# A change to a kernel

A Trainium2 kernel in raw Bass. Each change is traced through the code before it is run; then its result is given, and at the end why.

## The inputs

From the reference program:

~~~python
kernel_name = 'mk_dlrm_tower_d1_rec_r8_0ae9fb'
~~~

The reference program's inputs, by name, type and shape:

~~~text
dense_ctx: float32 [1024, 16]
ids: int32 [1024, 39]
tbl_0: float32 [12500, 16]
tbl_1: float32 [12500, 16]
tbl_2: float32 [1000, 16]
tbl_3: float32 [1000, 16]
tbl_4: float32 [12500, 16]
tbl_5: float32 [1250, 16]
tbl_6: float32 [125000, 16]
tbl_7: float32 [1250, 16]
tbl_8: float32 [1250, 16]
tbl_9: float32 [12500, 16]
tbl_10: float32 [1250, 16]
tbl_11: float32 [125000, 16]
tbl_12: float32 [125000, 16]
tbl_13: float32 [1000, 16]
tbl_14: float32 [12500, 16]
tbl_15: float32 [1250, 16]
tbl_16: float32 [1000, 16]
tbl_17: float32 [12500, 16]
tbl_18: float32 [1000, 16]
tbl_19: float32 [1250, 16]
tbl_20: float32 [12500, 16]
tbl_21: float32 [125000, 16]
tbl_22: float32 [1000, 16]
tbl_23: float32 [1000, 16]
tbl_24: float32 [125000, 16]
tbl_25: float32 [1250, 16]
tbl_26: float32 [125000, 16]
tbl_27: float32 [125000, 16]
tbl_28: float32 [1000, 16]
tbl_29: float32 [12500, 16]
tbl_30: float32 [12500, 16]
tbl_31: float32 [12500, 16]
tbl_32: float32 [1000, 16]
tbl_33: float32 [125000, 16]
tbl_34: float32 [12500, 16]
tbl_35: float32 [1000, 16]
tbl_36: float32 [12500, 16]
tbl_37: float32 [12500, 16]
tbl_38: float32 [12500, 16]
W_top1: float32 [400, 512]
b_top1: float32 [512]
W_top2: float32 [512, 256]
b_top2: float32 [256]
W_top3: float32 [256, 1]
L0_rec_W0: float32 [128, 1521]
L0_rec_b0: float32 [128]
L0_rec_W1: float32 [128, 4992]
L0_rec_b1: float32 [128]
L0_rec_W2: float32 [128, 4992]
L0_rec_b2: float32 [128]
~~~

## The kernel

This version passes the check below.

~~~python
import concourse.bass as bass
from concourse import mybir
from contextlib import ExitStack
FIELDS, D, H = 39, 16, 128
P = 128
TABLES = FIELDS
def build_tower(nc, dense_ctx, ids, tables, W_top1, b_top1, W_top2, b_top2, W_top3, W0, b0, W1, b1, W2, b2, out):
    f32, f32r, i32 = mybir.dt.float32, mybir.dt.float32r, mybir.dt.int32
    ALU = mybir.AluOpType
    ACT = mybir.ActivationFunctionType
    AX = mybir.AxisListType
    BATCH = ids.shape[0]
    CHUNKS = BATCH // P
    COLS = D * P
    HALF = COLS // 2
    SHIFTS = FIELDS // 2 + 1
    PER_TILE = P // FIELDS
    PAIR_TILES = -(-SHIFTS // PER_TILE)
    SHIFTS_OF = [min(PER_TILE, SHIFTS - PER_TILE * t) for t in range(PAIR_TILES)]
    ROWS_OF = [n * FIELDS for n in SHIFTS_OF]
    FIRST_SLOTS = 4
    BANK = 512
    GROUP = BANK // H
    GROUPS = -(-FIELDS // GROUP)
    TILES = 2 * PAIR_TILES
    TILE = [(half, t) for half in range(2) for t in range(PAIR_TILES)]
    SLOT_BEFORE = [16 * sum(SHIFTS_OF[TILE[k][1]] for k in range(i % 2, i, 2)) for i in range(TILES + 2)]
    RING = 4
    SAMPLES_PER_G = P // D
    G_GROUPS = P // SAMPLES_PER_G
    GCOLS = FIELDS + 1
    M1, M2 = W_top1.shape[1], W_top2.shape[1]
    DENSE = dense_ctx.shape[1]
    ACT_GROUPS = [(1, 3, 5, 7, 9) if 8 <= d <= 13 else (1, 3, 6, 8) for d in range(D)]
    WIDTH = [min(GROUP, FIELDS - GROUP * g) for g in range(GROUPS)]
    ACT_BEFORE = [[sum(WIDTH[h] for h in range(g) if h in ACT_GROUPS[d]) for g in range(GROUPS + 1)]
                  for d in range(D)]
    DVE_BEFORE = [[sum(WIDTH[:g]) - ACT_BEFORE[d][g] for g in range(GROUPS + 1)] for d in range(D)]
    TERMS = [ACT_BEFORE[d][GROUPS] + 2 for d in range(D)]
    FOLDS = {21: (21, 11, 6, 3), 18: (18, 9, 5, 3)}
    def scaled(c, d, g):
        if d < 0:
            c, d = c - 1, d + D
        return (sum(len(a) for a in ACT_GROUPS) * c + sum(len(a) for a in ACT_GROUPS[:d])
                + sum(h <= g for h in ACT_GROUPS[d]))
    def summed(c, d, fields):
        if d < 0:
            c, d = c - 1, d + D
        return sum(v[GROUPS] for v in DVE_BEFORE) * c + sum(v[GROUPS] for v in DVE_BEFORE[:d]) + fields
    TWO_AT = (6, 9)
    Z2_SLICES, Z2_FROM, Z2_AT_ONCE = (0, 1, 2), 4, 2
    XB_SLICES, XB_AT = (0, 1), 6
    DENSE_SLICE = 2
    H1_SLICE, H1_AT = 3, (6, 7, 8, 9)
    H2_SLICE = 4
    Y_SLICE, Y_AT = 5, 7
    MOVE_SLICE = 5
    X0T_SLICES = (6, 7)
    G_FIRST = 8
    TILES_MADE = {0: [7], 1: [8, 9], 2: [None, 10], 3: [11], 4: [12], 5: [13],
                  8: [None, 0], 9: [1], 10: [2], 11: [3], 12: [4, 5], 13: [None, 6]}
    L0_AT = ((2, 4), (7, 8))
    X1_HI_AT = {1: (6, 7), 0: (15, 2)}
    X1_LO_AT = {1: (7, 1), 0: (15, 4)}
    Z0_AT = {1: (7, 6), 0: (15, 7)}
    MID, MOVE_MID, HI_MID = 3, 2, (5, 9)
    MADE_MID, LO_MID, BLOCK_MID = (1, 6), ((0, 9), (1, 3)), (2, 5)
    GATHERS = (3, 4, 4, 3, 0, 0, 3, 3, 2, 2, 2, 2, 2, 2, 3, 4)
    INDEX_SLICE = 6
    LATE = sum(GATHERS[:INDEX_SLICE])
    assert sum(GATHERS) == FIELDS
    LO_MID_FIRST = ((1, 2), (1, 7))
    X2_WRITES = {13: 0, 3: 1, 6: 2}
    X2_LAST_AFTER = 9
    X2_SLOTS = 8
    QUARTERS = 4
    ctx = ExitStack()
    with ctx:
        def sb(name, shape, dt=f32):
            return ctx.enter_context(nc.sbuf_tensor(name, shape, dt))
        def sem(name):
            return ctx.enter_context(nc.semaphore(name))
        w1_hi = sb("w1_hi", [P, FIELDS * H], f32r)
        w1_lo = sb("w1_lo", [P, FIELDS * H], f32r)
        w2_t = sb("w2_t", [P, FIELDS * H])
        v_hi = sb("v_hi", [PER_TILE * FIELDS, PAIR_TILES, H], f32r)
        v_lo = sb("v_lo", [PER_TILE * FIELDS, PAIR_TILES, H], f32r)
        wtop1 = sb("wtop1", [P, 4, M1])
        wtop2 = sb("wtop2", [P, M1 // P, M2])
        wtop3 = sb("wtop3", [P, M2 // P])
        btop1 = sb("btop1", [P, M1 // P])
        btop2 = sb("btop2", [P, M2 // P])
        b0_col = sb("b0_col", [P, 1])
        b2_col = sb("b2_col", [P, 1])
        b0_sum = sb("b0_sum", [P, 1])
        b2_sum = sb("b2_sum", [P, 1])
        b1_rows = sb("b1_rows", [P, H])
        ident = sb("ident", [P, P])
        own = sb("own", [P, SAMPLES_PER_G])
        ids_sb = sb("ids_sb", [P, CHUNKS, FIELDS], i32)
        idx = sb("idx", [P, FIELDS], i32)
        e_in = sb("e_in", [P, FIELDS, D])
        e_mid = sb("e_mid", [P, 2 * FIELDS, D])
        e_cur = sb("e_cur", [P, FIELDS, D])
        x0_t = sb("x0_t", [2 * FIELDS, COLS])
        x0_rep = sb("x0_rep", [PER_TILE * FIELDS, HALF])
        pairs = sb("pairs", [PER_TILE * FIELDS, 2, HALF])
        pairs_hi = sb("pairs_hi", [PER_TILE * FIELDS, 2, HALF], f32r)
        pairs_lo = sb("pairs_lo", [PER_TILE * FIELDS, 2, HALF], f32r)
        x1_hi = sb("x1_hi", [P, COLS], f32r)
        x1_lo = sb("x1_lo", [P, COLS], f32r)
        terms = sb("terms", [P, 2, max(TERMS), H])
        x2_s = sb("x2_s", [P, X2_SLOTS, H])
        x2_r = sb("x2_r", [P, G_GROUPS, H])
        xb = [sb(f"xb{i}", [P, G_GROUPS, FIELDS]) for i in range(2)]
        blocks = sb("blocks", [P, 2, SAMPLES_PER_G, GCOLS])
        g_t = sb("g_t", [P, GCOLS, P])
        z0_part = sb("z0_part", [P, P])
        z0_new = sb("z0_new", [P, P])
        z0_old = sb("z0_old", [P, P])
        dense_raw = sb("dense_raw", [P, DENSE])
        y_sb = sb("y_sb", [P, CHUNKS])
        z2_sb = g_t[:, 0, :]
        dense_t = g_t[0:DENSE, 1, :]
        h2_sb = g_t[:, 2:2 + M2 // P, :]
        h1_sb = g_t[:, 4:4 + M1 // P, :]
        w12_raw = g_t[:, :, :].rearrange("p j b -> p (j b)")[:, 0:FIELDS * H]
        w0_raw = x2_r[:, :, :].rearrange("p g h -> p (g h)")[:, 0:FIELDS * FIELDS]
        more_pairs = x2_r[:, :, :].rearrange("p (s g) h -> p s (g h)", s=2)[0:PER_TILE * FIELDS, :, :]
        v_raw = x2_s[:, :, :].rearrange("p d h -> p (d h)")[:, 0:SHIFTS * FIELDS]
        ring = ctx.enter_context(nc.psum_tensor("ring", [P, RING, BANK], f32))
        l0_ps = ctx.enter_context(nc.psum_tensor("l0_ps", [P, HALF], f32))
        side = ctx.enter_context(nc.psum_tensor("side", [P, 2, BANK], f32))
        def pair_slot(chunk, i):
            if isinstance(chunk, int) and chunk == 0 and i < PAIR_TILES:
                s = i % FIRST_SLOTS
                count = sum(16 * SHIFTS_OF[k] for k in range(s, i + 1, FIRST_SLOTS))
                return pairs[:, s, :] if s < 2 else more_pairs[:, s - 2, :], pair_in[s], count
            s = i % 2
            return (pairs[:, s, :], pair_in[s],
                    loads(chunk, s) + SLOT_BEFORE[i] + 16 * SHIFTS_OF[TILE[i][1]])
        def loads(chunk, s):
            elsewhere = sum(16 * SHIFTS_OF[i] for i in range(PAIR_TILES) if i % 2 == s and i % FIRST_SLOTS >= 2)
            return SLOT_BEFORE[TILES + s] * chunk - elsewhere
        y_dram = out.rearrange("(c p) o -> p (c o)", p=P)
        x2_dram = nc.dram_tensor("x2_scratch", [D, P, H], f32, kind="Internal").ap()
        w0_in, w1_in, w2_in, ids_in, dense_in, small_in, top_in = (
            sem(n) for n in ("w0_in", "w1_in", "w2_in", "ids_in", "dense_in", "small_in", "top_in"))
        consts_made, zeroed, own_made = sem("consts_made"), sem("zeroed"), sem("own_made")
        bias_sums, v_made = sem("bias_sums"), sem("v_made")
        setup_ps, setup_hi, setup_lo = sem("setup_ps"), sem("setup_hi"), sem("setup_lo")
        idx_ready, gathered, e_cur_ready, e_mid_ready, xb_moved = (
            sem("idx_ready"), sem("gathered"), sem("e_cur_ready"), sem("e_mid_ready"), sem("xb_moved"))
        x0t_ps, x0t_ready, xb_ps, xb_ready = sem("x0t_ps"), sem("x0t_ready"), sem("xb_ps"), sem("xb_ready")
        rep_in = sem("rep_in")
        pair_in = [sem(f"pair_in{s}") for s in range(FIRST_SLOTS)]
        pair_made, pair_hi, pair_lo, pair_used = sem("pair_made"), sem("pair_hi"), sem("pair_lo"), sem("pair_used")
        x1_hi_ready, x1_lo_ready, z0_summed, z0_ready, z0_kept = (
            sem("x1_hi_ready"), sem("x1_lo_ready"), sem("z0_summed"), sem("z0_ready"), sem("z0_kept"))
        y_group, act_group, dve_unit = sem("y_group"), sem("act_group"), sem("dve_unit")
        folded, x2_done = sem("folded"), sem("x2_done")
        x2_out = [sem(f"x2_out{i}") for i in range(2)]
        x2_in = sem("x2_in")
        dense_ps, dense_ready = sem("dense_ps"), sem("dense_ready")
        block_made, g_ps, g_ready = sem("block_made"), sem("g_ps"), sem("g_ready")
        z2_ps, z2_ready, h1_ps, h1_ready, h2_ps, h2_ready, y_ps, y_ready, y_out = (
            sem(n) for n in ("z2_ps", "z2_ready", "h1_ps", "h1_ready", "h2_ps", "h2_ready", "y_ps", "y_ready",
                             "y_out"))
        block = ctx.enter_context(nc.Block())
        def after(eng, semaphore, count):
            if not isinstance(count, int) or count > 0:
                eng.wait_ge(semaphore, count)
        def steps(eng, step):
            step(-1, layer1=False, following=True, previous=False, mlp=False, gathers=True)
            step(0, layer1=True, following=True, previous=False, mlp=False, gathers=True)
            step(1, layer1=True, following=True, previous=True, mlp=False, gathers=True)
            with eng.Fori(2, CHUNKS - 2) as c:
                step(c, layer1=True, following=True, previous=True, mlp=True, gathers=True)
            step(CHUNKS - 2, layer1=True, following=True, previous=True, mlp=True, gathers=False)
            step(CHUNKS - 1, layer1=True, following=False, previous=True, mlp=True, gathers=False)
            step(CHUNKS, layer1=False, following=False, previous=True, mlp=True, gathers=False)
            step(CHUNKS + 1, layer1=False, following=False, previous=False, mlp=True, gathers=False)
        def tiles_made(c, d, layer1, following):
            if d < D // 2:
                return [(c, i) for i in TILES_MADE.get(d, ())] if layer1 else []
            return [(c + 1, i) for i in TILES_MADE.get(d, ())] if following else []
        def halves(c, layer1, following):
            return [(1, c)] * layer1 + [(0, c + 1)] * following
        SETUP_W1, SETUP_W2 = GROUPS, GROUPS
        SETUP_V = -(-PAIR_TILES // 4)
        SETUP = SETUP_V + SETUP_W1 + SETUP_W2
        @block.sync
        def _(sp):
            sp.dma_start(ids_sb[:, :, :], ids.rearrange("(c p) f -> p c f", p=P)).then_inc(ids_in, 16)
            sp.dma_start(w0_raw, W0).then_inc(w0_in, 16)
            sp.dma_start(w12_raw, W1).then_inc(w1_in, 16)
            col = lambda a: a.rearrange("(p o) -> p o", o=1)
            sp.dma_start(b0_col[:, :], col(b0)).then_inc(small_in, 16)
            sp.dma_start(b2_col[:, :], col(b2)).then_inc(small_in, 16)
            sp.dma_start(b1_rows[:, :], b1.rearrange("(o h) -> o h", o=1).to_broadcast([P, H])).then_inc(small_in, 16)
            sp.dma_start(wtop1[:, 0:3, :], W_top1[0:3 * P, :].rearrange("(t p) m -> p t m", p=P)).then_inc(top_in, 16)
            sp.dma_start(wtop1[0:DENSE, 3, :], W_top1[3 * P:, :]).then_inc(top_in, 16)
            sp.dma_start(wtop2[:, :, :], W_top2.rearrange("(t p) m -> p t m", p=P)).then_inc(top_in, 16)
            with nc.allow_non_contiguous_dma(reason="a few hundred words onto the partitions"):
                sp.dma_start(wtop3[:, :], W_top3.rearrange("(t p) o -> p (t o)", p=P)).then_inc(top_in, 16)
                sp.dma_start(btop1[:, :], b_top1.rearrange("(t p) -> p t", p=P)).then_inc(top_in, 16)
                sp.dma_start(btop2[:, :], b_top2.rearrange("(t p) -> p t", p=P)).then_inc(top_in, 16)
            sp.wait_ge(setup_ps, SETUP - SETUP_W2)
            sp.dma_start(w12_raw, W2).then_inc(w2_in, 16)
            def step(c, layer1, following, previous, mlp, gathers):
                def pair_tile(chunk, i):
                    half, t = TILE[i]
                    products, loaded, _ = pair_slot(chunk, i)
                    if isinstance(chunk, int) and chunk == 0 and i < PAIR_TILES:
                        after(sp, pair_lo, i - FIRST_SLOTS + 1)
                        after(sp, v_made, 1)
                    else:
                        after(sp, pair_lo, TILES * chunk + i - 1)
                    for n in range(SHIFTS_OF[t]):
                        s = PER_TILE * t + n
                        sp.dma_start(products[n * FIELDS:(n + 1) * FIELDS, :],
                                     x0_t[s:s + FIELDS, half * HALF:(half + 1) * HALF]).then_inc(loaded, 16)
                def rep(chunk, half):
                    after(sp, x0t_ready, 4 * chunk + 2 * half + 2)
                    after(sp, pair_made, PAIR_TILES * (2 * chunk + half))
                    for n in range(PER_TILE):
                        sp.dma_start(x0_rep[n * FIELDS:(n + 1) * FIELDS, :],
                                     x0_t[0:FIELDS, half * HALF:(half + 1) * HALF]).then_inc(rep_in, 16)
                def x2_write(chunk, q):
                    n = D // QUARTERS
                    after(sp, x2_done, D * chunk + n * (q + 1))
                    after(sp, x2_in, 16 * chunk)
                    x = n * q % X2_SLOTS
                    sp.dma_start(x2_dram[n * q:n * (q + 1), :, :].rearrange("d b h -> b d h"),
                                 x2_s[:, x:x + n, :]).then_inc(x2_out[q % 2], 16)
                def x2_back():
                    x2_write(c - 1, QUARTERS - 1)
                    for i in range(2):
                        after(sp, x2_out[i], 32 * c)
                    after(sp, g_ps, G_GROUPS * (c - 1))
                    sp.dma_start(x2_r[:, :, :],
                                 x2_dram.rearrange("d (b g) h -> (d b) g h", g=G_GROUPS)
                                 ).then_inc(x2_in, 16)
                if mlp:
                    after(sp, dense_ps, c - 2)
                    sp.dma_start(dense_raw[:, :], dense_ctx[bass.ds((c - 2) * P, P), :]).then_inc(dense_in, 16)
                if previous and not layer1:
                    x2_back()
                for half, chunk in ((1, c), (0, c + 1)):
                    if not (layer1 if half == 1 else following):
                        continue
                    rep(chunk, half)
                    for i in range(PAIR_TILES * half, PAIR_TILES * (half + 1)):
                        pair_tile(chunk, i)
                        if previous and i == X2_LAST_AFTER:
                            x2_back()
                        if layer1 and following and i in X2_WRITES:
                            x2_write(c, X2_WRITES[i])
                if layer1 and not following:
                    for q in range(QUARTERS - 1):
                        x2_write(c, q)
            steps(sp, step)
            for c0, c1 in ((0, CHUNKS - 1), (CHUNKS - 1, CHUNKS)):
                sp.wait_ge(y_ready, c1)
                with nc.allow_non_contiguous_dma(reason="a thousand words off the partitions"):
                    sp.dma_start(y_dram[:, c0:c1], y_sb[:, c0:c1]).then_inc(y_out, 16)
            sp.wait_ge(y_out, 32)
            for i in range(2):
                sp.wait_ge(x2_out[i], 32 * CHUNKS)
        @block.gpsimd
        def _(pool):
            def gather(chunk, f):
                nc.gpsimd.indirect_dma_start(
                    e_in[:, f, :], None, tables[f], bass.IndirectOffsetOnAxis(ap=idx[:, f:f + 1], axis=0)
                ).then_inc(gathered, 16)
            pool.wait_ge(ids_in, 16)
            nc.gpsimd.tensor_copy(idx[:, :], ids_sb[:, 0, :]).then_inc(idx_ready, 1)
            nc.gpsimd.memset(ident[:, :], 0.0).then_inc(zeroed, 1)
            pool.wait_ge(zeroed, 1)
            nc.gpsimd.affine_select(out=ident[:, :], in_=ident[:, :], compare_op=ALU.not_equal, fill=1.0, base=0,
                                    pattern=[[-1, P]], channel_multiplier=1).then_inc(consts_made, 1)
            pool.wait_ge(idx_ready, 1)
            for f in range(FIELDS):
                gather(0, f)
            def step(c, layer1, following, previous, mlp, gathers):
                def next_index():
                    pool.wait_ge(gathered, 16 * FIELDS * (c + 2))
                    nc.gpsimd.tensor_copy(idx[:, :], ids_sb[:, c + 2, :]).then_inc(idx_ready, 1)
                if not layer1:
                    if gathers:
                        next_index()
                        pool.wait_ge(idx_ready, c + 3)
                        pool.wait_ge(e_mid_ready, c + 2)
                        for f in range(FIELDS - LATE):
                            gather(c + 2, f)
                    return
                for d in range(D):
                    t = terms[:, d % 2]
                    n = D * c + d
                    after(pool, act_group, scaled(c, d, GROUPS - 1))
                    after(pool, dve_unit, summed(c, d, DVE_BEFORE[d][GROUPS]))
                    if d % (D // QUARTERS) == 0:
                        q = d // (D // QUARTERS)
                        after(pool, x2_out[q % 2], 32 * c + 16 * (q // 2))
                    for i, terms_left in enumerate(FOLDS[TERMS[d]]):
                        w = terms_left // 2
                        nc.gpsimd.tensor_tensor(t[:, 0:w, :], t[:, 0:w, :], t[:, terms_left - w:terms_left, :],
                                                ALU.add).then_inc(folded, 1)
                        if i == 0 and d == INDEX_SLICE and gathers:
                            next_index()
                            pool.wait_ge(idx_ready, c + 3)
                            pool.wait_ge(e_mid_ready, c + 2)
                        pool.wait_ge(folded, 4 * n + i + 1)
                    nc.gpsimd.tensor_tensor(x2_s[:, d % X2_SLOTS, :], t[:, 0, :], t[:, 1, :],
                                            ALU.add).then_inc(x2_done, 1)
                    if following and d < INDEX_SLICE:
                        for f in range(FIELDS - LATE + sum(GATHERS[:d]), FIELDS - LATE + sum(GATHERS[:d + 1])):
                            gather(c + 1, f)
                    if gathers and d >= INDEX_SLICE:
                        for f in range(sum(GATHERS[INDEX_SLICE:d]), sum(GATHERS[INDEX_SLICE:d + 1])):
                            gather(c + 2, f)
            steps(pool, step)
        @block.scalar
        def _(act):
            def setup_copy(batch, dst, rows, width):
                act.wait_ge(setup_ps, batch + 1)
                nc.scalar.activation(dst, ring[0:rows, batch % RING, 0:width], ACT.Copy).then_inc(setup_hi, 1)
            batch = 0
            for q in range(SETUP_V):
                act.wait_ge(setup_ps, batch + 1)
                for i, t in enumerate(range(4 * q, min(4 * q + 4, PAIR_TILES))):
                    rows = ROWS_OF[t]
                    last = nc.scalar.activation(v_hi[0:rows, t, :], ring[0:rows, batch % RING, i * H:(i + 1) * H],
                                                ACT.Copy)
                last.then_inc(setup_hi, 1)
                batch += 1
            for dst in (w1_hi, w2_t):
                for q in range(GROUPS):
                    n = min(BANK, FIELDS * H - BANK * q)
                    setup_copy(batch, dst[:, BANK * q:BANK * q + n], P, n)
                    batch += 1
            def step(c, layer1, following, previous, mlp, gathers):
                def x1_half(chunk, half):
                    after(act, pair_used, PAIR_TILES * (2 * chunk + half + 1))
                    after(act, y_group, GROUPS * (D * (chunk - 1) + D // 2 * (half + 1)))
                    nc.scalar.activation(x1_hi[:, half * HALF:(half + 1) * HALF], l0_ps[:, :], ACT.Identity,
                                         bias=b0_col[:, 0:1]).then_inc(x1_hi_ready, 1)
                def move_x0(d):
                    if following and d == MOVE_SLICE:
                        after(act, gathered, 16 * FIELDS * (c + 2))
                        after(act, x0t_ps, 4 * (c + 1))
                        after(act, e_cur_ready, c + 1)
                        for i in range(2):
                            last = nc.scalar.activation(e_mid[:, i * FIELDS:(i + 1) * FIELDS, :], e_in[:, :, :],
                                                        ACT.Copy)
                        last.then_inc(e_mid_ready, 1)
                    if d == 1 and previous:
                        after(act, block_made, G_GROUPS * (c - 1))
                        after(act, xb_ready, 2 * c)
                        nc.scalar.activation(xb[1][:, :, :], xb[0][:, :, :], ACT.Copy).then_inc(xb_moved, 1)
                def pair_upper(d, k):
                    made = tiles_made(c, d, layer1, following)
                    if k < len(made) and made[k][1] is not None:
                        chunk, i = made[k]
                        n = TILES * chunk + i
                        rows = ROWS_OF[TILE[i][1]]
                        after(act, pair_made, n + 1)
                        after(act, pair_used, n - 1)
                        nc.scalar.activation(pairs_hi[0:rows, i % 2, :], pair_slot(chunk, i)[0][0:rows, :],
                                             ACT.Copy).then_inc(pair_hi, 1)
                def evacuate_g(chunk, r):
                    for g in (r, r + 1):
                        after(act, g_ps, G_GROUPS * chunk + g + 1)
                        after(act, y_ps, chunk)
                        nc.scalar.activation(
                            g_t[:, :, g::G_GROUPS],
                            side[:, g % 2, 0:SAMPLES_PER_G * GCOLS].rearrange("p (b j) -> p j b", j=GCOLS),
                            ACT.Copy).then_inc(g_ready, 1)
                def side_work(d):
                    e = d - 1
                    if following and e in X0T_SLICES:
                        for q in range(2 * X0T_SLICES.index(e), 2 * X0T_SLICES.index(e) + 2):
                            after(act, x0t_ps, 4 * (c + 1) + q + 1)
                            for s in range(2):
                                if layer1:
                                    after(act, pair_in[s], loads(c + 1, s))
                            after(act, rep_in, 16 * PER_TILE * 2 * (c + 1))
                            after(act, xb_ps, 2 * (c + 1))
                            nc.scalar.activation(x0_t[:, q * BANK:(q + 1) * BANK], side[0:2 * FIELDS, q % 2, :],
                                                 ACT.Copy).then_inc(x0t_ready, 1)
                    if layer1 and e in XB_SLICES:
                        n = G_GROUPS // 2
                        q = XB_SLICES.index(e)
                        after(act, xb_ps, 2 * c + q + 1)
                        after(act, xb_moved, c)
                        nc.scalar.activation(xb[0][:, n * q:n * (q + 1), :], side[:, 1, 0:n * FIELDS],
                                             ACT.Copy).then_inc(xb_ready, 1)
                    if mlp and e < 0:
                        evacuate_g(c - 2, G_GROUPS - 2)
                    if previous and G_FIRST <= e:
                        evacuate_g(c - 1, 2 * (e - G_FIRST))
                    if mlp and e == Z2_SLICES[-1]:
                        after(act, z2_ps, c - 1)
                        nc.scalar.activation(z2_sb, side[:, 0, 0:P], ACT.Identity,
                                             bias=b2_sum[:, 0:1]).then_inc(z2_ready, 1)
                    if mlp and e == DENSE_SLICE:
                        after(act, dense_ps, c - 1)
                        nc.scalar.activation(dense_t, side[0:DENSE, 1, 0:P], ACT.Copy).then_inc(dense_ready, 1)
                    if mlp and e == H1_SLICE:
                        after(act, h1_ps, c - 1)
                        for m in range(M1 // P):
                            last = nc.scalar.activation(h1_sb[:, m, :], side[:, 1, m * P:(m + 1) * P], ACT.Relu,
                                                        bias=btop1[:, m:m + 1])
                        last.then_inc(h1_ready, 1)
                    if mlp and e == H2_SLICE:
                        after(act, h2_ps, c - 1)
                        for m in range(M2 // P):
                            last = nc.scalar.activation(h2_sb[:, m, :], side[:, 0, m * P:(m + 1) * P], ACT.Relu,
                                                        bias=btop2[:, m:m + 1])
                        last.then_inc(h2_ready, 1)
                    if mlp and e == Y_SLICE:
                        after(act, y_ps, c - 1)
                        nc.scalar.activation(y_sb[:, bass.ds(c - 2, 1)], side[:, 1, 0:1], ACT.Copy).then_inc(y_ready, 1)
                for d in range(D):
                    if not layer1:
                        move_x0(d)
                        side_work(d)
                        for k in range(2):
                            pair_upper(d, k)
                        for half, chunk in halves(c, layer1, following):
                            if d == X1_HI_AT[half][0]:
                                x1_half(chunk, half)
                        continue
                    n = D * c + d
                    if d == 0:
                        act.wait_ge(e_cur_ready, c + 1)
                    after(act, x2_done, n - 1)
                    for g in range(GROUPS):
                        if g == MID:
                            side_work(d)
                        for half, chunk in halves(c, layer1, following):
                            if (d, g) == X1_HI_AT[half]:
                                x1_half(chunk, half)
                        if g == MOVE_MID:
                            move_x0(d)
                        if g in HI_MID:
                            pair_upper(d, HI_MID.index(g))
                        if g not in ACT_GROUPS[d]:
                            continue
                        after(act, y_group, GROUPS * n + g + 1)
                        for i in range(WIDTH[g]):
                            j = GROUP * g + i
                            last = nc.scalar.activation(terms[:, d % 2, ACT_BEFORE[d][g] + i, :],
                                                        ring[:, (GROUPS * d + g) % RING, i * H:(i + 1) * H], ACT.Copy,
                                                        scale=e_cur[:, j, d:d + 1])
                        last.then_inc(act_group, 1)
            act.wait_ge(small_in, 48)
            act.wait_ge(bias_sums, 2)
            act.wait_ge(top_in, 96)
            steps(act, step)
        @block.vector
        def _(dve):
            dve.wait_ge(w0_in, 16)
            nc.vector.tensor_copy(v_raw[:, 0:FIELDS], w0_raw[:, 0:FIELDS * FIELDS:FIELDS + 1])
            for s in range(1, SHIFTS):
                for i0, i1, a, b in ((0, FIELDS - s, s, FIELDS * s),
                                     (FIELDS - s, FIELDS, s - FIELDS, FIELDS * (s - FIELDS))):
                    step40 = FIELDS + 1
                    n = i1 - i0
                    x = step40 * i0 + a
                    y = step40 * i0 + b
                    last = nc.vector.tensor_tensor(
                        v_raw[:, s * FIELDS + i0:s * FIELDS + i1],
                        w0_raw[:, x:x + step40 * (n - 1) + 1:step40],
                        w0_raw[:, y:y + step40 * (n - 1) + 1:step40], ALU.add)
            last.then_inc(v_made, 1)
            dve.wait_ge(small_in, 48)
            nc.vector.tensor_scalar(b0_sum[:, :], b0_col[:, :], float(D), None, ALU.mult).then_inc(bias_sums, 1)
            nc.vector.tensor_scalar(b2_sum[:, :], b2_col[:, :], float(D), None, ALU.mult).then_inc(bias_sums, 1)
            dve.wait_ge(consts_made, 1)
            nc.vector.tensor_reduce(own[:, :], ident[:, :].rearrange("p (d b) -> p b d", d=D), AX.X,
                                    ALU.add).then_inc(own_made, 1)
            dve.wait_ge(own_made, 1)
            for i in range(2):
                nc.vector.tensor_copy(blocks[:, i, :, FIELDS], own[:, :])
            for t in range(PAIR_TILES):
                rows = ROWS_OF[t]
                if t % 4 == 0:
                    dve.wait_ge(setup_hi, t // 4 + 1)
                last = nc.vector.tensor_tensor(v_lo[0:rows, t, :], ring[0:rows, t // 4, t % 4 * H:(t % 4 + 1) * H],
                                               v_hi[0:rows, t, :].bitcast(f32), ALU.subtract)
                if t % 4 == 3 or t == PAIR_TILES - 1:
                    last.then_inc(setup_lo, 1)
            for q in range(GROUPS):
                batch = SETUP_V + q
                n = min(BANK, FIELDS * H - BANK * q)
                dve.wait_ge(setup_hi, batch + 1)
                nc.vector.tensor_tensor(w1_lo[:, BANK * q:BANK * q + n], ring[:, batch % RING, 0:n],
                                        w1_hi[:, BANK * q:BANK * q + n].bitcast(f32),
                                        ALU.subtract).then_inc(setup_lo, 1)
            def step(c, layer1, following, previous, mlp, gathers):
                def x1_lower(chunk, half):
                    x = slice(half * HALF, (half + 1) * HALF)
                    after(dve, x1_hi_ready, 2 * chunk + half + 1)
                    nc.vector.scalar_tensor_tensor(out=x1_lo[:, x], in0=l0_ps[:, :], scalar=b0_col[:, 0:1],
                                                   in1=x1_hi[:, x].bitcast(f32), op0=ALU.add,
                                                   op1=ALU.subtract).then_inc(x1_lo_ready, 1)
                def z0_half(chunk, half):
                    dst = z0_part if half == 0 else z0_new
                    if half == 1 and not (isinstance(chunk, int) and chunk == 0):
                        after(dve, h1_ps, chunk - 1)
                        nc.vector.tensor_copy(z0_old[:, :], z0_new[:, :]).then_inc(z0_kept, 1)
                        dve.wait_ge(z0_kept, chunk)
                    nc.vector.tensor_reduce(dst[:, :], l0_ps[:, :].rearrange("p (d b) -> p b d", b=P),
                                            AX.X, ALU.add).then_inc(z0_summed, 1)
                    if half == 1:
                        after(dve, z0_summed, 2 * chunk + 2)
                        nc.vector.scalar_tensor_tensor(out=z0_new[:, :], in0=z0_part[:, :], scalar=b0_sum[:, 0:1],
                                                       in1=z0_new[:, :], op0=ALU.add,
                                                       op1=ALU.add).then_inc(z0_ready, 1)
                def make_block(d, i):
                    if previous and G_FIRST <= d < G_FIRST + G_GROUPS // 2:
                        g = 2 * (d - G_FIRST) + i
                        if g == 0:
                            after(dve, xb_moved, c)
                        n = G_GROUPS * (c - 1) + g
                        after(dve, g_ps, n - g if g < 2 else n - 1)
                        shape = [P, SAMPLES_PER_G, FIELDS]
                        nc.vector.tensor_tensor(
                            blocks[:, g % 2, :, 0:FIELDS],
                            xb[1][:, g:g + 1, :].to_broadcast(shape),
                            own[:, :].unsqueeze(2).to_broadcast(shape), ALU.mult).then_inc(block_made, 1)
                def side_work(d, g):
                    if g in BLOCK_MID:
                        make_block(d, BLOCK_MID.index(g))
                    for k, (chunk, i) in enumerate(tiles_made(c, d, layer1, following)):
                        if i is not None and g == MADE_MID[k]:
                            half, t = TILE[i]
                            rows = ROWS_OF[t]
                            after(dve, rep_in, 16 * PER_TILE * (2 * chunk + half + 1))
                            products, loaded, count = pair_slot(chunk, i)
                            after(dve, loaded, count)
                            nc.vector.tensor_tensor(products[0:rows, :], x0_rep[0:rows, :], products[0:rows, :],
                                                    ALU.mult).then_inc(pair_made, 1)
                    for k in range(2):
                        slices_later, at = (LO_MID if layer1 else LO_MID_FIRST)[k]
                        made = tiles_made(c, d - slices_later, layer1, following)
                        if g == at and k < len(made) and made[k][1] is not None:
                            chunk, i = made[k]
                            n = TILES * chunk + i
                            rows = ROWS_OF[TILE[i][1]]
                            after(dve, pair_hi, n + 1)
                            after(dve, pair_used, n - 1)
                            nc.vector.tensor_tensor(pairs_lo[0:rows, i % 2, :], pair_slot(chunk, i)[0][0:rows, :],
                                                    pairs_hi[0:rows, i % 2, :].bitcast(f32),
                                                    ALU.subtract).then_inc(pair_lo, 1)
                    for half, chunk in halves(c, layer1, following):
                        if (d, g) == X1_LO_AT[half]:
                            x1_lower(chunk, half)
                        if (d, g) == Z0_AT[half]:
                            z0_half(chunk, half)
                if layer1:
                    after(dve, act_group, scaled(c, -1, GROUPS - 1))
                    after(dve, dve_unit, summed(c, 0, 0))
                    after(dve, e_mid_ready, c + 1)
                    nc.vector.tensor_copy(e_cur[:, :, :], e_mid[:, 0:FIELDS, :]).then_inc(e_cur_ready, 1)
                    dve.wait_ge(e_cur_ready, c + 1)
                for d in range(D):
                    n = D * c + d
                    if layer1:
                        after(dve, x2_done, n - 1)
                    unit = 0
                    for g in range(GROUPS):
                        side_work(d, g)
                        if not layer1:
                            continue
                        if g in ACT_GROUPS[d]:
                            continue
                        after(dve, y_group, GROUPS * n + g + 1)
                        for i in range(WIDTH[g]):
                            j = GROUP * g + i
                            y = ring[:, (GROUPS * d + g) % RING, i * H:(i + 1) * H]
                            acc = terms[:, d % 2, TERMS[d] - 2 + unit % 2, :]
                            if unit == 0:
                                nc.vector.scalar_tensor_tensor(out=acc, in0=y, scalar=e_cur[:, j, d:d + 1],
                                                               in1=b1_rows[:, :], op0=ALU.mult,
                                                               op1=ALU.add).then_inc(dve_unit, 1)
                            elif unit == 1:
                                nc.vector.tensor_scalar(acc, y, e_cur[:, j, d:d + 1], None,
                                                        ALU.mult).then_inc(dve_unit, 1)
                            else:
                                after(dve, dve_unit, summed(c, d, unit - 1))
                                nc.vector.scalar_tensor_tensor(out=acc, in0=y, scalar=e_cur[:, j, d:d + 1],
                                                               in1=acc, op0=ALU.mult,
                                                               op1=ALU.add).then_inc(dve_unit, 1)
                            unit += 1
            steps(dve, step)
        @block.tensor
        def _(pe):
            pe.wait_ge(consts_made, 1)
            batch = 0
            def bank_free(batch):
                after(pe, setup_hi, batch - RING + 1)
                after(pe, setup_lo, min(batch - RING + 1, SETUP_V + SETUP_W1))
            pe.wait_ge(v_made, 1)
            for q in range(SETUP_V):
                bank_free(batch)
                for i, t in enumerate(range(4 * q, min(4 * q + 4, PAIR_TILES))):
                    x = PER_TILE * FIELDS * t
                    rows = ROWS_OF[t]
                    last = nc.tensor.transpose(ring[0:rows, batch % RING, i * H:(i + 1) * H], v_raw[:, x:x + rows],
                                               ident[:, :])
                last.then_inc(setup_ps, 1)
                batch += 1
            for loaded in (w1_in, w2_in):
                pe.wait_ge(loaded, 16)
                for q in range(GROUPS):
                    bank_free(batch)
                    for i, j in enumerate(range(GROUP * q, min(GROUP * (q + 1), FIELDS))):
                        last = nc.tensor.transpose(ring[:, batch % RING, i * H:(i + 1) * H],
                                                   w12_raw[:, j * H:(j + 1) * H], ident[:, :])
                    last.then_inc(setup_ps, 1)
                    batch += 1
            def step(c, layer1, following, previous, mlp, gathers):
                def layer0(chunk, i, x):
                    half, t = TILE[i]
                    rows = ROWS_OF[t]
                    n = 2 * chunk + half
                    if x == 0:
                        if t == 0:
                            after(pe, x1_hi_ready, n)
                            after(pe, x1_lo_ready, n)
                            after(pe, z0_summed, n)
                        after(pe, pair_lo, TILES * chunk + i + 1)
                    p_hi, p_lo = pairs_hi[0:rows, i % 2, x:x + BANK], pairs_lo[0:rows, i % 2, x:x + BANK]
                    acc = l0_ps[:, x:x + BANK]
                    nc.tensor.matmul(acc, v_hi[0:rows, t, :], p_hi, start=(t == 0), stop=False)
                    nc.tensor.matmul(acc, v_lo[0:rows, t, :], p_hi, start=False, stop=False)
                    last = nc.tensor.matmul(acc, v_hi[0:rows, t, :], p_lo, start=False, stop=(t == PAIR_TILES - 1))
                    if x:
                        last.then_inc(pair_used, 1)
                def side_work(d, g):
                    if mlp and d in Z2_SLICES:
                        j0 = Z2_AT_ONCE * (GROUPS * Z2_SLICES.index(d) + g - Z2_FROM)
                        if j0 == 0:
                            after(pe, g_ready, G_GROUPS * (c - 1))
                        for j in range(max(j0, 0), min(j0 + Z2_AT_ONCE, FIELDS)):
                            last = nc.tensor.matmul(side[:, 0, 0:P], w2_t[:, j * H:(j + 1) * H], g_t[:, j, :],
                                                    start=(j == 0), stop=(j == FIELDS - 1))
                            if j == FIELDS - 1:
                                last.then_inc(z2_ps, 1)
                    if layer1 and d in XB_SLICES and g == XB_AT:
                        q = XB_SLICES.index(d)
                        n = G_GROUPS // 2
                        for i in range(n):
                            r = q * n + i
                            last = nc.tensor.transpose(side[:, 1, i * FIELDS:(i + 1) * FIELDS],
                                                       x0_t[0:FIELDS, r::G_GROUPS],
                                                       ident[0:FIELDS, 0:FIELDS])
                        last.then_inc(xb_ps, 1)
                    if mlp and d == DENSE_SLICE and g == GROUPS - 1:
                        after(pe, dense_in, 16 * (c - 1))
                        if layer1:
                            after(pe, xb_ready, 2 * (c + 1))
                        nc.tensor.transpose(side[0:DENSE, 1, 0:P], dense_raw[:, :], ident[:, :]).then_inc(dense_ps, 1)
                    if mlp and d == H1_SLICE and g in H1_AT:
                        m = H1_AT.index(g)
                        last_chunk = isinstance(c, int) and c == CHUNKS + 1
                        if m == 0:
                            after(pe, z2_ready, c - 1)
                            after(pe, z0_ready, c - 1)
                            after(pe, dense_ready, c - 1)
                            if not last_chunk:
                                after(pe, z0_kept, c - 1)
                        z0 = z0_new if last_chunk else z0_old
                        for k, z in enumerate((z0[:, :], g_t[:, FIELDS, :], z2_sb, dense_t)):
                            rows = DENSE if k == 3 else P
                            last = nc.tensor.matmul(side[:, 1, m * P:(m + 1) * P],
                                                    wtop1[0:rows, k, m * P:(m + 1) * P], z,
                                                    start=(k == 0), stop=(k == 3))
                        if m == M1 // P - 1:
                            last.then_inc(h1_ps, 1)
                    if mlp and d == H2_SLICE and g in TWO_AT:
                        after(pe, h1_ready, c - 1)
                        m = TWO_AT.index(g)
                        for k in range(M1 // P):
                            last = nc.tensor.matmul(side[:, 0, m * P:(m + 1) * P],
                                                    wtop2[:, k, m * P:(m + 1) * P], h1_sb[:, k, :],
                                                    start=(k == 0), stop=(k == M1 // P - 1))
                        if m == M2 // P - 1:
                            last.then_inc(h2_ps, 1)
                    if mlp and d == Y_SLICE and g == Y_AT:
                        after(pe, h2_ready, c - 1)
                        for k in range(M2 // P):
                            last = nc.tensor.matmul(side[:, 1, 0:1], h2_sb[:, k, :], wtop3[:, k:k + 1],
                                                    start=(k == 0), stop=(k == M2 // P - 1))
                        last.then_inc(y_ps, 1)
                    if following and d in X0T_SLICES and g in TWO_AT:
                        q = 2 * X0T_SLICES.index(d) + TWO_AT.index(g)
                        if q == 0:
                            after(pe, h2_ready, c - 1)
                            after(pe, y_ready, c - 1)
                            after(pe, xb_ready, 2 * (c + 1))
                            after(pe, g_ready, G_GROUPS * (c - 1))
                            after(pe, e_mid_ready, c + 2)
                        after(pe, x0t_ready, 4 * (c + 1) + q - 1)
                        for i in range(4):
                            last = nc.tensor.transpose(side[0:2 * FIELDS, q % 2, i * P:(i + 1) * P],
                                                       e_mid[:, :, 4 * q + i], ident[:, :])
                        last.then_inc(x0t_ps, 1)
                    if previous and G_FIRST <= d and g in TWO_AT:
                        r = 2 * (d - G_FIRST) + TWO_AT.index(g)
                        if r == 0:
                            if following:
                                after(pe, x0t_ready, 4 * (c + 2))
                            elif layer1:
                                after(pe, xb_ready, 2 * (c + 1))
                            after(pe, h2_ready, c - 1)
                            after(pe, y_ready, c - 1)
                            after(pe, x2_in, 16 * c)
                        n = G_GROUPS * (c - 1) + r
                        after(pe, block_made, n + 1)
                        if r >= 2:
                            after(pe, g_ready, n - 1)
                        nc.tensor.matmul(side[:, r % 2, 0:SAMPLES_PER_G * GCOLS], x2_r[:, r, :],
                                         blocks[:, r % 2, :, :].rearrange("p b j -> p (b j)"),
                                         start=True, stop=True).then_inc(g_ps, 1)
                    for (chunk, i), at in zip(tiles_made(c, d - 1, layer1, following), L0_AT):
                        if i is not None and g in at:
                            layer0(chunk, i, at.index(g) * BANK)
                for d in range(D):
                    if layer1 and d % (D // 2) == 0:
                        k = 2 * c + d // (D // 2) + 1
                        after(pe, x1_hi_ready, k)
                        after(pe, x1_lo_ready, k)
                    x = slice(d * P, (d + 1) * P)
                    for g in range(GROUPS):
                        if layer1:
                            width = WIDTH[g] * H
                            w = slice(g * BANK, g * BANK + width)
                            if d in XB_SLICES and g == XB_AT:
                                after(pe, x0t_ready, 4 * (c + 1))
                                after(pe, xb_ready, 2 * c + XB_SLICES.index(d))
                                if mlp:
                                    after(pe, g_ready, G_GROUPS * (c - 1))
                            e, b = (d, g - RING) if g >= RING else (d - 1, g - RING + GROUPS)
                            if b in ACT_GROUPS[e]:
                                after(pe, act_group, scaled(c, e, b))
                            else:
                                after(pe, dve_unit, summed(c, e, DVE_BEFORE[e][b + 1]))
                            acc = ring[:, (GROUPS * d + g) % RING, 0:width]
                            nc.tensor.matmul(acc, x1_hi[:, x], w1_hi[:, w], start=True, stop=False)
                            nc.tensor.matmul(acc, x1_hi[:, x], w1_lo[:, w], start=False, stop=False)
                            nc.tensor.matmul(acc, x1_lo[:, x], w1_hi[:, w], start=False,
                                             stop=True).then_inc(y_group, 1)
                        side_work(d, g)
            pe.wait_ge(top_in, 96)
            pe.wait_ge(setup_hi, SETUP)
            pe.wait_ge(setup_lo, SETUP_V + SETUP_W1)
            steps(pe, step)
_TABLES = [f"tbl_{f}" for f in range(TABLES)]
_INS = (["dense_ctx", "ids"] + _TABLES + ["W_top1", "b_top1", "W_top2", "b_top2", "W_top3"]
        + [f"L0_rec_{kind}{layer}" for layer in range(3) for kind in "Wb"])
def kernel(**inputs):
    import numpy as _np
    import concourse.bacc as _bacc
    from concourse import mybir as _mybir
    from concourse.bass_utils import run_bass_kernel_spmd as _run
    nc = _bacc.Bacc("TRN2", target_bir_lowering=False, num_devices=1)
    arrays, aps = {}, {}
    for name in _INS:
        a = _np.ascontiguousarray(inputs[name])
        arrays[f"in_{name}"] = a
        aps[name] = nc.dram_tensor(f"in_{name}", a.shape, _mybir.dt.from_np(a.dtype), kind="ExternalInput").ap()
    batch = arrays["in_ids"].shape[0]
    out = nc.dram_tensor("out_y", (batch, 1), _mybir.dt.float32, kind="ExternalOutput").ap()
    build_tower(nc, aps["dense_ctx"], aps["ids"], [aps[t] for t in _TABLES], aps["W_top1"], aps["b_top1"],
                aps["W_top2"], aps["b_top2"], aps["W_top3"], aps["L0_rec_W0"], aps["L0_rec_b0"], aps["L0_rec_W1"],
                aps["L0_rec_b1"], aps["L0_rec_W2"], aps["L0_rec_b2"], out)
    return _run(nc, [arrays], core_ids=[0]).results[0]["out_y"]
~~~

## The check

Each version is built for the chip and then run in the instruction-level simulator with its race detector on. The run must end, and the outputs must be finite and agree with the reference within bounds. A version can fail by a data race, a semaphore race, a deadlock, NaN or inf, wrong values, a read of memory that it has not written, or a refusal by the build. The simulator fills memory that was never written with NaN and refuses most reads of bytes that still belong to an earlier tile.

## Change 1, to the kernel above

~~~diff
--- before.py
+++ after.py
@@ -31,7 +31,7 @@
     GCOLS = FIELDS + 1
     M1, M2 = W_top1.shape[1], W_top2.shape[1]
     DENSE = dense_ctx.shape[1]
-    ACT_GROUPS = [(1, 3, 5, 7, 9) if 8 <= d <= 13 else (1, 3, 6, 8) for d in range(D)]
+    ACT_GROUPS = [(1, 3, 5, 7, 9) if 7 <= d <= 13 or d in (0, 15) else (1, 3, 6, 8) for d in range(D)]
     WIDTH = [min(GROUP, FIELDS - GROUP * g) for g in range(GROUPS)]
     ACT_BEFORE = [[sum(WIDTH[h] for h in range(g) if h in ACT_GROUPS[d]) for g in range(GROUPS + 1)]
                   for d in range(D)]
@@ -57,12 +57,12 @@
     MOVE_SLICE = 5
     X0T_SLICES = (6, 7)
     G_FIRST = 8
-    TILES_MADE = {0: [7], 1: [8, 9], 2: [None, 10], 3: [11], 4: [12], 5: [13],
+    TILES_MADE = {0: [7], 1: [8, 9], 2: [10], 3: [11], 4: [12], 5: [13],
                   8: [None, 0], 9: [1], 10: [2], 11: [3], 12: [4, 5], 13: [None, 6]}
     L0_AT = ((2, 4), (7, 8))
     X1_HI_AT = {1: (6, 7), 0: (15, 2)}
     X1_LO_AT = {1: (7, 1), 0: (15, 4)}
-    Z0_AT = {1: (7, 6), 0: (15, 7)}
+    Z0_AT = {1: (7, 7), 0: (15, 9)}
     MID, MOVE_MID, HI_MID = 3, 2, (5, 9)
     MADE_MID, LO_MID, BLOCK_MID = (1, 6), ((0, 9), (1, 3)), (2, 5)
     GATHERS = (3, 4, 4, 3, 0, 0, 3, 3, 2, 2, 2, 2, 2, 2, 3, 4)
@@ -249,7 +249,8 @@
                 for half, chunk in ((1, c), (0, c + 1)):
                     if not (layer1 if half == 1 else following):
                         continue
-                    rep(chunk, half)
+                    if layer1:
+                        rep(chunk, half)
                     for i in range(PAIR_TILES * half, PAIR_TILES * (half + 1)):
                         pair_tile(chunk, i)
                         if previous and i == X2_LAST_AFTER:
@@ -425,6 +426,11 @@
                     if not layer1:
                         move_x0(d)
                         side_work(d)
+                        if following and d == X0T_SLICES[0] + 1:
+                            act.wait_ge(x0t_ready, 2)
+                            for n in range(PER_TILE):
+                                act.dma_start(x0_rep[n * FIELDS:(n + 1) * FIELDS, :],
+                                              x0_t[0:FIELDS, 0:HALF]).then_inc(rep_in, 16)
                         for k in range(2):
                             pair_upper(d, k)
                         for half, chunk in halves(c, layer1, following):
~~~

### Trace

1. Hunks in order.
- `ACT_GROUPS`: slices 0, 7 and 15 join 8–13 with five Scalar groups. This touches `terms`, the `ring` banks, `act_group` and `dve_unit`.
- `TILES_MADE[2]`: tile 10 moves from position 1 to position 0. This touches `pairs`, `pairs_hi`, `pairs_lo`, `pair_made`, `pair_hi`, `pair_lo` and `pair_used`.
- `Z0_AT`: the reductions over `l0_ps` move from (7,6) to (7,7) and from (15,7) to (15,9).
- SP `step`: `rep(chunk, half)` runs only under `if layer1`. This touches `x0_rep`, `x0_t`, `rep_in`, and the waits on `x0t_ready` and `pair_made`.
- Scalar `step`, not `layer1`: at d = 7 it waits for `x0t_ready` 2 and issues three DMAs into `x0_rep`, each adding 16 to `rep_in`.

2. Split of groups. `WIDTH` is 4 for g = 0..8 and 3 for g = 9. Five groups give 4·4+3 = 19 Scalar terms, so `TERMS` = 21; four groups give 16, so 18. Both are keys of `FOLDS`, each with four entries, so `4 * n + i + 1` still counts right. `max(TERMS)` stays 21. For 21 the folds run 21→11→6→3→2, and the last add takes terms 0 and 1.

3. Do the counts across chunks still agree? `scaled` and `summed` add up the lists themselves. At c = 0, d = −1, g = 9, `scaled` gives −T + T = 0, and `after` skips it. At d = 0, g = 0 the PE looks back to slice 15, group 6, now a Vector group. `if b in ACT_GROUPS[e]` with e = −1 picks entry 15, and `summed(c, -1, DVE_BEFORE[-1][7])` names the matching count. These follow the new split.

4. Could slice 0 with five groups stall against the x-block work? PE at (0,6) waits for `g_ready`, which Scalar raises in `side_work(0)` at g = 3, after group 1 only. Scalar's group 5 needs PE's group 5, which precedes that wait. PE at (1,6) waits for `xb_ready` 2c+1, raised at Scalar (1,3). No cycle.

5. Tile 10, middle chunk. Vector now makes it at (2,1), Scalar rounds it at (2,5), Vector takes the lower part at (2,9), and PE uses it at (3,2) and (3,4). Tile 9 is made at (1,6), rounded at (1,9), lowered at (2,3) and used at (2,7),(2,8). The order of each counter, tile 9 before tile 10, holds for made, hi, lo and used.

6. Can Scalar at (2,5) overwrite `pairs_hi` slot 0 too soon? `after(act, pair_used, n - 1)` demands tile 8, used by PE at (2,2) and (2,4). Those need the lower part of tile 8, written at (1,9). Closed.

7. Is tile 10's load stuck behind `x2_back` on SP? That follows tile 9 and waits for `x2_done` 16c, `x2_out`, and `g_ps` 16(c−1). Vector entering slice 2 has already waited for `x2_done` 16c+1, and the `g_ps` count comes from step c−1. No path leads back to Vector (2,1).

8. Later reductions. PE's first `layer0` of the next half waits for `z0_summed`, at d = 1 for tile 7 and d = 9 for tile 0. Vector reaches (15,9) and (7,7) without needing those. Scalar's reads of `l0_ps` finish before Vector's lower part through `x1_hi_ready`, and Vector's reduction follows on the same queue. `after(pe, z0_summed, n)` still guards the bank.

9. The new Scalar DMAs. Only step −1 has `following` without `layer1`. At d = 7, `side_work(7)` has e = 6 and copies q = 0, 1 into `x0_t[:, 0:1024]`, raising `x0t_ready` to 2. The wait then covers those copies' completion. The three DMAs read columns 0..1023; the copies at d = 8 write 1024..2047. The Trainium skill's DMA page allows plain DMAs from the Scalar queue, so the operand is legal.

10. Does sharing `rep_in` between queues make a count ambiguous? Scalar gives 48. SP's next `rep(0, 1)` adds 48 only after `pair_made` 7, and the first product waits for `rep_in` 48. So the two groups are ordered.

11. The removed call, with its waits. `rep(0, 0)` began with `after(sp, x0t_ready, 4 * chunk + 2 * half + 2)`, which is `x0t_ready` ≥ 2; its `pair_made` wait was for 0. After it SP ran `pair_tile(0, 0)`. Does that have its own wait on `x0_t`?
   For chunk 0, i < 7, it has `after(sp, pair_lo, i - FIRST_SLOTS + 1)`, which is −3, −2, −1, 0 for i = 0..3, all skipped, and `after(sp, v_made, 1)`. `v_made` is raised by Vector once `v_raw` is summed from `w0_raw`; it says nothing about `x0_t`.

12. Could an earlier SP wait imply it? Before the steps SP has only `sp.wait_ge(setup_ps, SETUP - SETUP_W2)`: 2 + 10 = 12 setup batches of PE transposes of `v_raw` and `W1`. SP then issues `W2` into `w12_raw`. PE reaches its steps only after `w2_in`, then needs `e_mid_ready` 1 before the X0T transposes, and Scalar copies `x0_t` after those. So nothing before `pair_tile(0, 0)` stands for a written `x0_t`.

13. First trip: for tile 0 SP issues `products[0:39] <- x0_t[0:39, 0:1024]`, then rows 1..39 and 2..40, and it issues tiles 0..3 without holding. The writer is `nc.scalar.activation(x0_t[:, q * BANK:(q + 1) * BANK], ...)` in step −1. Its own guard, `after(act, pair_in[s], ...)`, stands under `if layer1`, so it is skipped there, and the `rep_in` wait is for 0. Neither direction is ordered: SP's reads and Scalar's writes of the same bytes have no semaphore between them. The order of separate queues gives nothing, since the skill's overview says engines synchronise only through semaphores.

14. What the reads would return: `x0_t` has no writer before, so on the likely timing the loads carry the NaN fill into `pairs` and `more_pairs`. Vector multiplies them only after `rep_in` 48, which follows Scalar's first two copies. So the conflicting write comes before any product shows the NaN.

15. Weighing: the regrouping, tile 10, the reductions and `rep_in` close. The fault is the lost `x0t_ready` wait before the seven tile loads of chunk 0. It is an unordered read and write of `x0_t` on every schedule, with a never-written read as its other face and NaN downstream. The forecast is that the race detector names the pair DMA loads against Scalar's copies into `x0_t`; a report of the unwritten read is the nearest alternative.

Verdict before the run: it fails with a data race (chance of passing: 3 in 100).

### Result

The version read memory that it had not written, or went out of bounds.

~~~text
RuntimeError: Attempt to read data for sbuf tensor x0_t (id: 28) accessed memory that's uninitialized
~~~

## Trying a fix

Step 11 found it: the message's tensor x0_t (id: 28) is the source of the seven chunk 0 tile loads. The else branch restores x0t_ready 2 for SP, enough for columns 0..1023, without the SP rep; the Scalar DMAs stay.

~~~diff
--- before.py
+++ after.py
@@ -252,4 +252,6 @@
                     if layer1:
                         rep(chunk, half)
+                    else:
+                        after(sp, x0t_ready, 4 * chunk + 2 * half + 2)
                     for i in range(PAIR_TILES * half, PAIR_TILES * (half + 1)):
                         pair_tile(chunk, i)
~~~

Only step -1 takes the else branch, with chunk 0 and half 0, so the count is 2. Scalar raises it at d = 7 without needing any tile load, so no cycle arises. The later copies write columns 1024 and up. Scalar adds 48 to rep_in before SP's next rep, which waits for pair_made 7. The regrouping and the moved tile 10 could still hide a fault, but their recounted waits close. Chance of passing: 91 in 100.

The patched version passed the check.

The run confirms that the restored wait suffices, though the patched version was not run on a chip. It cures the fault and adds no order that the passing kernel lacked. The wait could also stand in `pair_tile`'s chunk 0 branch. "the seven chunk 0 tile loads" is inexact: chunk 0 has 14 tiles, seven in half 0. No run tested the regrouping, tile 10 or `Z0_AT` alone.

## Why change 1 failed

A wait on a queue also covers what is issued behind it. Before the change, `after(sp, x0t_ready, 4 * chunk + 2 * half + 2)` at the head of `rep(chunk, half)` protected the pair loads as well as the `x0_rep` loads. Moving the latter to Scalar does not carry that cover to SP.

A chip would be harmed: the Trainium skill's overview says engines synchronise only through semaphores, so nothing keeps the loads of tiles 0 to 3 from bringing stale bytes into `pairs` and `more_pairs` (not run).

The trace in hindsight. Steps 11 to 13 found the cause; the ranking in steps 14 and 15 was wrong. Step 14 says "the conflicting write comes before any product shows the NaN", which assumes that a DMA may read unwritten bytes silently and that trouble shows only downstream. The check lists "a read of memory that it has not written" as a failure of its own, and such a read by a DMA, as here, fails where it happens. Step 12 already held the order: SP issues `W2` and then the loads, while the first write of `x0_t` waits for `W2` to land, ten more setup batches and the transposes.

Step 15 also blames "seven tile loads". Tiles 4 to 6 wait for `pair_lo` 1 to 3; that needs `pair_made`, whose product waits for `rep_in` 48, raised by Scalar's DMAs after `x0t_ready` 2. Only tiles 0 to 3 are open. The patched version holds all seven at one wait before tile 0.

To carry over. When a call is moved to another queue, list the waits it held and find which later instructions on the old queue relied on them. If the unordered read is of a buffer's first contents and the writer lies far behind it, expect the unwritten read to be reported ahead of the race.
